# A change to a kernel

A Trainium2 kernel in raw Bass. Each change is traced through the code before it is run; then its result is given, and at the end why.

## The inputs

From the reference program:

~~~python
kernel_name = 'mk_xattn_ffn_d4_seqx_r4_756ab0'
~~~

The reference program's inputs, by name, type and shape:

~~~text
x: float32 [16, 256, 256]
ctx_2048: float32 [16, 256, 512]
itok_Bx1_68_817: int32 [16, 1]
mask_BxS2_if0: int32 [16, 256]
mask_BxS2_ik0: int32 [16, 256]
mask_BxS2_fk1: float32 [16, 256]
L0_xattn_b: float32 [256]
L0_ffn_router_w: float32 [256, 8]
L0_ffn_w1: float32 [8, 256, 1024]
L0_ffn_w2: float32 [8, 1024, 256]
L0_ffn_bias: float32 [1, 1, 256]
L1_xattn_W_in: float32 [256, 256]
L1_xattn_b_in: float32 [256]
L1_xattn_g_res: float32 [256]
L1_xattn_g_init: float32 [512]
L1_ffn_gate_w: float32 [8, 256]
L1_ffn_w_gate: float32 [8, 256, 352]
L1_ffn_w_up: float32 [8, 256, 352]
L1_ffn_w_down: float32 [8, 352, 256]
L1_ffn_sw_gate: float32 [256, 352]
L1_ffn_sw_up: float32 [256, 352]
L1_ffn_sw_down: float32 [352, 256]
L1_ffn_shared_gate_w: float32 [1, 256]
L2_xattn_b: float32 [1]
L2_ffn_n1_w: float32 [256]
L2_ffn_n2_w: float32 [256]
L2_ffn_wq: float32 [256, 256]
L2_ffn_wk: float32 [256, 256]
L2_ffn_wv: float32 [256, 256]
L2_ffn_wo: float32 [256, 256]
L2_ffn_qn_w: float32 [16]
L2_ffn_kn_w: float32 [16]
L2_ffn_gate_w: float32 [4, 256]
L2_ffn_e0_up: float32 [512, 256]
L2_ffn_e0_down: float32 [256, 512]
L2_ffn_e1_w1: float32 [512, 256]
L2_ffn_e1_w2: float32 [512, 256]
L2_ffn_e1_down: float32 [256, 512]
L2_ffn_e2_l1: float32 [512, 256]
L2_ffn_e2_l2: float32 [512, 512]
L2_ffn_e2_l3: float32 [512, 512]
L2_ffn_e2_l4: float32 [256, 512]
L2_ffn_e3_down: float32 [256, 256]
L2_ffn_e3_up: float32 [512, 256]
L2_ffn_e3_out: float32 [256, 512]
L3_xattn_W_src: float32 [512, 512]
L3_xattn_b_src: float32 [512]
L3_xattn_W_tgt: float32 [256, 256]
L3_xattn_b_tgt: float32 [256]
L3_xattn_W_out: float32 [256, 512]
L3_xattn_b_out: float32 [256]
L3_ffn_weight: float32 [256, 256]
L3_ffn_bias: float32 [256]
~~~

## The kernel

This version passes the check below. Parts that the changes do not touch are left out, as marked.

~~~python
from contextlib import ExitStack
import numpy as np
import concourse.bass as bass
from concourse import mybir
P = 128
F32 = mybir.dt.float32
BF16 = mybir.dt.bfloat16
I32 = mybir.dt.int32
U32 = mybir.dt.uint32
ALU = mybir.AluOpType
ACT = mybir.ActivationFunctionType
AX = mybir.AxisListType
F16 = mybir.dt.float16
B, S, D = 16, 256, 256
DC = 512
NT = B * S // P
TB = S // P
# ... lines 18 to 48 left out
    def sb(self, name, shape, dt=F32):
        return self.stack.enter_context(self.nc.sbuf_tensor(f"{self.name}_{name}", shape, dt))
    def ps(self, name, shape=(P, 512), dt=F32):
        return self.stack.enter_context(self.nc.psum_tensor(f"{self.name}_{name}", list(shape), dt))
    def sem(self, name):
        s = self.nc.alloc_semaphore(name=f"{self.name}_{name}")
        self.sems.append(s)
        return s
def bc(ap, n):
    return ap.unsqueeze(2).to_broadcast([ap.shape[0], ap.shape[1], n])
class Norm:
# ... lines 60 to 70 left out
    def place(self, st):
# ... lines 72 to 81 left out
        if self.by_act:
            self.rooted_in = [st.sem(f"n_rooted_in{i}") for i in range(2)]
            self.turn = st.sb("n_turn", [P, NT])
# ... lines 85 to 99 left out
    def rooted(self, eng, q, which=0):
        if self.given is None:
            eng.wait_ge(self.roots[which], q + 1)
        elif q == self.NQ - 1:
# ... lines 104 to 106 left out
    def gather(self, dve, t):
        dve.wait_ge(self.stats_done, t + 1)
        self.nc.vector.bn_aggr(self.mv[:, t, :], self.stats[:, t, :]).then_inc(self.mv_done, 1)
        if t % self.GQ == self.GQ - 1:
            dve.wait_ge(self.mv_done, t + 1)
            g = slice(t + 1 - self.GQ, t + 1)
            self.nc.vector.tensor_scalar(self.sq[:, g], self.mv[:, g, 1], LN_EPS, None, ALU.add
                                         ).then_inc(self.root_in[0], 1)
    def invert(self, dve, which, q):
        if self.by_act:
            nc, g = self.nc, slice(q * self.GQ, (q + 1) * self.GQ)
            a, r, w = (self.sq, self.sq2)[which][:, g], (self.rstd, self.rstd2)[which][:, g], self.turn[:, g]
# ... lines 119 to 124 left out
    def act_root(self, act, which, q):
        if self.by_act and q < self.NQ:
            g = slice(q * self.GQ, (q + 1) * self.GQ)
# ... lines 128 to 130 left out
    def statistics(self, dve, q):
# ... lines 132 to 138 left out
        g = slice(q * self.GQ, (q + 1) * self.GQ)
# ... lines 140 to 147 left out
    def second(self, dve, q):
        if self.double:
            nc, g = self.nc, slice(q * self.GQ, (q + 1) * self.GQ)
# ... lines 151 to 155 left out
    def apply(self, dve, q):
        nc, g = self.nc, slice(q * self.GQ, (q + 1) * self.GQ)
# ... lines 158 to 161 left out
        elif self.live is not None:
# ... lines 163 to 188 left out
    def on_vector(self, dve, before=lambda dve, q: None, after=lambda dve: None):
# ... lines 190 to 229 left out
    def root(self, pool, which, q):
        if which == 0 or self.double:
            g = slice(q * self.GQ, (q + 1) * self.GQ)
            if self.given is None:
                pool.wait_ge(self.root_in[which], q + 1)
            elif which == 1:
# ... lines 236 to 239 left out
    def on_pool(self, pool, before=lambda pool, q: None):
# ... lines 241 to 292 left out
    def hi_part(self, act, n):
        act.wait_ge(self.t_turned, n + 1)
        self.nc.scalar.activation(self.turned[0][:, :, n * S:(n + 1) * S],
                                  self.ps[n % 4][:, :, :, :].rearrange("p k u q -> p k (u q)"), ACT.Copy
# ... lines 297 to 334 left out
def attention_stage(nc, g, name, heads, kv, q_res, out_res, keys=None, causal=False, clears=(), moments=None):
    dh = D // heads
    rows = 1024 // heads
    per = P // rows
    aux = 3 * dh
    vw = 2 * dh
    G = P // vw
    HALF = heads // 2
    NH = 2 * B
# ... lines 344 to 351 stand in the diff
    query_from = [0, P] if causal else [0, 0]
    t_at = [0, S]
    used = sum(key_to)
    bias = None if keys is None else g.bias[keys]
    with Stage(nc, name) as st:
        kvb = st.sb("kv", [P, 2, TB, 2 * D])
# ... lines 358 to 364 stand in the diff
        oT = [st.sb(f"oT{i}", [P, 2, S]) for i in range(2)]
        pf = [st.sb(f"pf{i}", [P, TB * S]) for i in range(NPF)]
# ... lines 367 to 378 stand in the diff
            cut, mask_set = st.sem("cut"), st.sem("mask_set")
# ... lines 380 to 386 stand in the diff
        scoredT, probs, weighed = st.sem("scoredT"), st.sem("probs"), st.sem("weighed")
        summed, o_back, o_recip = st.sem("summed"), st.sem("o_back"), st.sem("o_recip")
        o_mul, o_done = st.sem("o_mul"), st.sem("o_done")
        if moments is not None:
            moments.place(st)
        if clears:
            per_step = [c.shape[0] // B // P for c in clears]
            zeros = st.sb("zeros", [P, max(per_step), 2 * D], F16)
            zeros_set = st.sem("zeros_set")
            cleared = [st.sem(f"cleared{i}") for i in range(len(clears))]
        n_consts = 3 + (1 if bias else 0)
        all_consts = n_consts + (2 if bias else 1)
        def slots():
            for j in range(-6, NH + 5):
                for i in range(HALF):
                    yield j, i, j * HALF + i
        def words(v):
            return v[:, :, :, :].rearrange("p t h r -> p (t h r)").bitcast(F32)
# ... lines 405 to 410 stand in the diff
                        if b >= 2:
                            sp.wait_ge(v_set, b - 1)
                        sp.dma_start(kvb[:, b % 2, :, :], kv[b, :, :].rearrange("(t p) d -> p t d", p=P)
                                     ).then_inc(kv_in[b % 2], 16)
# ... lines 415 to 419 left out
                            sp.dma_start(c[b * m * P:(b + 1) * m * P, :].rearrange("(p r) d -> p r d", p=P),
                                         zeros[:, 0:m, :]).then_inc(done, 16)
                    h = j - 1
                    if i == COPY_AT and 0 <= h < NH:
# ... lines 424 to 431 stand in the diff
            def _(pool):
                nc.gpsimd.memset(words(ks[0]), 0.0).then_inc(consts, 1)
                nc.gpsimd.tensor_copy(ident_h[:, :], g.ident[:, :]).then_inc(consts, 1)
                pool.wait_ge(consts, 1)
                nc.gpsimd.memset(ks[0][:, :, :, aux + 2:aux + 3], -1.0).then_inc(consts, 1)
                if bias:
                    pool.wait_ge(blank, 1)
                    nc.gpsimd.memset(qs[0][:, :, :, aux:aux + 2], 1.0).then_inc(consts, 1)
                def stack(b, part):
# ... lines 441 to 443 left out
                    sq, sk = qs[b % 2], ks[b % 2]
                    if part == 0:
                        pool.wait_ge(kv_in[b % 2], (b // 2 + 1) * 16)
                        if b == 0:
                            pool.wait_ge(consts, n_consts)
                        elif b == 1:
                            pool.wait_ge(blank, 3)
                            nc.gpsimd.memset(ks[1][:, :, :, aux + 2:aux + 3], -1.0).then_inc(consts, 1)
# ... lines 452 to 458 stand in the diff
                        nc.gpsimd.tensor_copy(sk[:, :, :, 0:dh], k).then_inc(k_hi, 1)
                        if bias:
                            for r in range(2):
                                nc.gpsimd.tensor_copy(
                                    sk[:, :, :, aux + r],
                                    bias[r][:, b * TB:(b + 1) * TB].unsqueeze(2).to_broadcast([P, TB, heads]))
                    elif part == 2:
# ... lines 466 to 468 left out
                    elif part == 3:
                        nc.gpsimd.tensor_copy(sk[:, :, :, 2 * dh:3 * dh], sk[:, :, :, 0:dh])
                    elif part == 4:
# ... lines 472 to 474 left out
                    elif part == 5:
                        nc.gpsimd.tensor_tensor(out=sk[:, :, :, dh:2 * dh], in0=k, in1=sk[:, :, :, 0:dh],
                                                op=ALU.subtract).then_inc(stacked, 1)
# ... lines 478 to 498 left out
                for j, i, n in slots():
                    b = (j + 4) // 2
                    if not causal and i == 0 and j % 2 == 0 and 0 <= b < B:
                        for part in range(7):
                            stack(b, part)
                    if causal and 0 <= n - LAG < N:
                        cut_late(n - LAG)
                    part = (j % 2 * HALF + i) // 2
                    if causal and i % 2 == 0 and part < 7 and 0 <= b < B:
                        stack(b, part)
                        if b == 0 and part == 6:
                            make_mask()
                    if i == HALF - 1 and out_res is None and 0 <= j - 4 < NH:
# ... lines 512 to 516 left out
            @block.tensor
            def _(pe):
                pe.wait_ge(consts, n_consts)
                def score(n, u):
                    h = n // HALF
# ... lines 522 to 533 stand in the diff
                def scoreT(n, u):
                    h = n // HALF
                    j, r0 = n % HALF // per, n % per * rows
                    if u == 0:
                        if n % HALF == 0:
                            pe.wait_ge(nm_in[h % 2], (h // 2 + 1) * 16 * per)
                        if n >= 2:
# ... lines 541 to 547 stand in the diff
                    h, b = w // 2, w // 4
                    if c == 0:
                        pe.wait_ge(cut if causal else probs, (w + 1) * G)
                        if w % 4 == 0:
                            pe.wait_ge(v_set, b + 1)
                        if w % 2 == 0 and h >= 2:
                            pe.wait_ge(o_mul, h - 1)
                    for lane in range(G):
                        n = w * G + lane
                        m = pe.matmul(O_ps[h % 2][lane * vw:(lane + 1) * vw, w % 2, query_from[c]:S],
                                      va[b % VR][:, c, n % heads, :],
                                      pf[n % NPF][:, t_at[c]:t_at[c] + S - query_from[c]],
# ... lines 560 to 593 stand in the diff
                    for s in range(2):
                        for u in range(TB):
                            m = pe.transpose(B_ps[h % 2][:, s * TB + u, :], oT[h % 2][:, s, u * P:u * P + P],
                                             g.ident[:, :])
                    m.then_inc(o_back, 1)
                for j, i, n in slots():
                    for u in range(TB):
                        if 0 <= n < N:
                            score(n, u)
                        if 0 <= n - LAG < N:
                            scoreT(n - LAG, u)
                    for c in range(TB):
                        w = n - LAG - G - 1 - c * APART
                        if w % G == 0 and 0 <= w < N:
                            weigh(w // G, c)
                    if i == BACK_AT and 0 <= j - 4 < NH:
# ... lines 610 to 625 stand in the diff
                    if h >= 2:
                        act.wait_ge(o_back, h - 1)
                    nc.scalar.activation(oT[h % 2][:, :, :], O_ps[h % 2][:, :, :], ACT.Copy).then_inc(summed, 1)
                def exps(n):
                    act.wait_ge(scoredT, n + 1)
                    if n >= NPF:
# ... lines 632 to 639 stand in the diff
                        exps(n - LAG)
            @block.vector
            def _(dve):
                nc.vector.memset(words(qs[0]), 0.0).then_inc(blank, 1)
                dve.wait_ge(blank, 1)
                first = q_res[:, 0:TB, :].rearrange("p t (h d) -> p t h d", d=dh)
                nc.vector.tensor_copy(qs[0][:, :, :, 0:dh], first).then_inc(q_first, 1)
                nc.vector.memset(words(ks[1]), 0.0).then_inc(blank, 1)
                dve.wait_ge(q_first, 1)
                nc.vector.tensor_copy(qs[0][:, :, :, dh:2 * dh], qs[0][:, :, :, 0:dh])
                nc.vector.tensor_tensor(qs[0][:, :, :, 2 * dh:3 * dh], first, qs[0][:, :, :, 0:dh], ALU.subtract
                                        ).then_inc(q_first, 1)
                nc.vector.memset(words(qs[1]), 0.0).then_inc(blank, 1)
                for v in va:
# ... lines 654 to 672 stand in the diff
                        if n >= 2:
                            dve.wait_ge(maxed, n - 1)
                        for u in range(TB):
                            m = nc.vector.tensor_tensor_reduce(
                                masked[n % 2][u][:, 0:key_to[u]], ps[:, s_at[u]:s_at[u] + key_to[u]],
                                mq[:, S - key_to[u]:S], 1.0, -3.0e38, ALU.add, ALU.max, mx[h % 2][:, u, i:i + 1])
                    else:
                        m = nc.vector.tensor_reduce(mx[h % 2][:, :, i], ps[:, :].rearrange("p (u k) -> p u k", u=TB),
                                                    AX.X, ALU.max)
                    m.then_inc(maxed, 1)
                def copy_max(h):
# ... lines 684 to 690 stand in the diff
                    sums = B_ps[h % 2].rearrange("p s (g e) -> p s g e", e=vw)
                    dve.wait_ge(o_back, h + 1)
                    if h:
                        dve.wait_ge(o_mul, h)
# ... lines 695 to 708 left out
                def stat_at(j):
                    b = (j - 6) // 2
                    if heads == 8:
                        return {2: (b, 0), 3: (b, 1)} if j % 2 == 0 else {}
                    if j == NH + 4:
# ... lines 714 to 721 stand in the diff
                        divide(j - 4)
                    if 0 <= n < N:
                        maxima(n)
                    if i == DIV_AT and heads == 16 and 0 <= j - 4 < NH:
# ... lines 726 to 817 left out
def turn_stage(nc, g, name, src, hi, lo, fetch=()):
    with Stage(nc, name) as st:
        ps = [st.ps(f"ps{i}", [P, KD, TB, P]) for i in range(4)]
        turned, hi_done, lo_done = st.sem("turned"), st.sem("hi_done"), st.sem("lo_done")
        fetched = st.sem("fetched")
        with nc.Block() as block:
# ... lines 824 to 839 left out
            def _(act):
                for n in range(NT // TB):
                    act.wait_ge(turned, n + 1)
                    nc.scalar.activation(hi[:, :, n * S:(n + 1) * S],
                                         ps[n % 4][:, :, :, :].rearrange("p k u q -> p k (u q)"), ACT.Copy
# ... lines 845 to 852 left out
def route_stage(nc, g, name, hi, lo, w, experts, c, kind, shared=False, to=None):
    E = experts
    n_cols = E + (1 if shared else 0)
    with Stage(nc, name) as st:
        wh, wl = st.sb("wh", [P, KD, n_cols], F16), st.sb("wl", [P, KD, n_cols], F16)
# ... lines 858 to 875 left out
        consts, step = st.sem("consts"), st.sem("step")
        w_split, logits, exp_in, exps = st.sem("w_split"), st.sem("logits"), st.sem("exp_in"), st.sem("exps")
        oh_done, ranks = st.sem("oh_done"), st.sem("ranks")
        with nc.Block() as block:
            @block.gpsimd
            def _(pool):
                nc.gpsimd.iota(order_i[:, :], pattern=[[-1, E]], base=E, channel_multiplier=0).then_inc(consts, 1)
                nc.gpsimd.memset(ones_b[:, :], 1.0).then_inc(consts, 1)
                nc.gpsimd.memset(zero[:, :], 1.0).then_inc(consts, 1)
                nc.gpsimd.iota(block_i[:, :], pattern=[[1, BLOCKS]], base=0, channel_multiplier=0
                               ).then_inc(consts, 1)
                nc.gpsimd.iota(lane_i[:, :], pattern=[[1, 1]], base=0, channel_multiplier=1).then_inc(consts, 1)
                pool.wait_ge(consts, 5)
                nc.gpsimd.affine_select(out=before_b[:, :], in_=ones_b[:, :], compare_op=ALU.is_gt, fill=0.0,
                                        base=0, pattern=[[1, P]], channel_multiplier=-1).then_inc(consts, 1)
                nc.gpsimd.tensor_copy(order[:, :], order_i[:, :]).then_inc(consts, 1)
                nc.gpsimd.tensor_copy(block_no[:, :], block_i[:, :]).then_inc(consts, 1)
                nc.gpsimd.tensor_copy(lane[:, :], lane_i[:, :]).then_inc(consts, 1)
            @block.tensor
            def _(pe):
# ... lines 896 to 904 left out
                if to is not None:
                    pe.wait_ge(consts, 9)
# ... lines 907 to 918 left out
            def _(dve):
# ... lines 920 to 941 left out
                dve.wait_ge(consts, 9)
# ... lines 943 to 1029 left out
class Layer:
    def __init__(self, fin, fout, func, gated=False):
        self.kt = [(k, min(P, fin - k)) for k in range(0, fin, P)]
        self.chunks = [(f, min(P, fout - f)) for f in range(0, fout, P)]
        self.fin, self.fout, self.func, self.gated = fin, fout, func, gated
class Expert:
    def __init__(self, hidden, fout_from, loads):
# ... lines 1037 to 1044 left out
        self.n_chunks = 2 * sum(len(l.chunks) for l in hidden)
        self.n_units = 2 * (len(hidden) + 1)
class Unit:
    def __init__(self, n, i, l, a, at, ready, free):
        self.n, self.i, self.l, self.a = n, i, l, a
        self.at, self.ready, self.free = at, ready, free
class Piece:
    def __init__(self, mat, slot, n, src, dst, cols, rows):
        self.mat, self.slot, self.n = mat, slot, n
        self.src, self.dst, self.cols, self.rows = src, dst, cols, rows
def experts_stage(nc, g, name, hi, lo, c, experts, rows_out=None, packed=None, send=None, bias=None, moments=None, pack=None, pour=None, raw=None):
# ... lines 1056 to 1065 left out
    RING = 4 if packed is None else 6
# ... lines 1067 to 1074 left out
    for first in range(0, NE, 1 if packed is None else 2):
        ex = experts[first]
        for i in range(NPAIR):
            split_to = {}
            for l in range(len(ex.hidden) + 1):
                for a in range(2):
# ... lines 1081 to 1085 left out
                    if l < len(ex.hidden):
                        lay = ex.hidden[l]
                        plan.append(Unit(n, i, l, a, chunk, ready, reads_of.get(key)))
                        for _ in lay.chunks:
                            wide = 2 if lay.gated and packed is None else 1
                            if bank + wide > 4:
                                bank = 0
                            used = list(range(bank, bank + wide))
                            bank = (bank + wide) % 4
# ... lines 1095 to 1110 left out
    for n, ex in enumerate(experts):
        at = 0
        for rows_, width in ex.mats if packed is None else ():
            full, rest = rows_ // P * width, rows_ % P
            slot = at_stage % NSTG
            for p in range(0, full, CUT):
                pieces.append(Piece(at_stage, slot, n, p, at + p, min(CUT, full - p), P))
            if rest:
                pieces.append(Piece(at_stage, slot, n, full, at + full, width, rest))
# ... lines 1120 to 1122 left out
            at += full + (width if rest else 0)
# ... lines 1124 to 1126 left out
    of_expert = [[k for k, p in enumerate(pieces) if p.n == n] for n in range(NE)] + [[]]
    with Stage(nc, name) as st:
        w_all = [st.sb(f"w{i}", [P, 2 * v], F16) for i, v in enumerate(cols)]
# ... lines 1130 to 1135 left out
        hh = [[st.sb(f"hh{a}{i}", [P, FT, gn], F16) for i in range(n_hbuf)] for a in range(2)]
        hl = [[st.sb(f"hl{a}{i}", [P, FT, gn], F16) for i in range(n_hbuf)] for a in range(2)]
# ... lines 1138 to 1141 left out
        if not by_pe:
            Y = [st.ps(f"Y{i}") for i in range(gt)]
            xT = [st.sb(f"xT{i}", [P, 2, KD, gn], F16) for i in range(RING if by_dma else 0)]
        else:
            pairs = [st.ps(f"Y{i}") for i in range(2)]
            Y = [pairs[u % 2][:, u // 2 * D:(u // 2 + 1) * D] for u in range(gt)]
            T = [st.ps(f"T{i}", [P, 2, KD, 2, P], F16) for i in range(2)]
            rb = [st.sb(f"rb{i}", [P, gt, 2 * D], F16) for i in range(RING)]
            xT = [st.sb(f"xT{i}", [P, 2, KD, gn], F16) for i in range(2)]
            ident_h = st.sb("ident_h", [P, P], F16)
# ... lines 1152 to 1170 left out
        for un in plan:
            ex = experts[un.n]
            if un.l < len(ex.hidden):
                for _ in ex.hidden[un.l].chunks:
# ... lines 1175 to 1190 left out
        with nc.Block() as block:
            @block.sync
            def _(sp):
                def load(n):
                    ex = experts[n]
                    for m, (a, b) in enumerate(ex.mats):
# ... lines 1197 to 1208 left out
                def store(n):
                    for a in range(2) if packed is None else (n % 2,):
                        at = n * tiles + (a * gt if packed is None else 0)
                        sp.wait_ge(added, at + gt)
                        sp.dma_start(rows_out[at * P:(at + gt) * P, :].rearrange("(t p) d -> p t d", p=P),
# ... lines 1214 to 1228 left out
                for n in range(NE):
# ... lines 1230 to 1233 left out
                    elif n == 0:
# ... lines 1235 to 1256 left out
            def _(pool):
                if by_pe:
                    nc.gpsimd.tensor_copy(ident_h[:, :], g.ident[:, :]).then_inc(ident_set, 1)
# ... lines 1260 to 1286 left out
            def _(pe):
                def turn(b):
                    if not by_pe or b >= BLKS:
                        return
                    pe.wait_ge(rows_in[b % RING], (b // RING + 1) * 16)
                    for j in range(HALVES):
                        h = b * HALVES + j
                        if h >= 2:
                            pe.wait_ge(copied, h - 1)
                        for r in range(2):
                            for k in range(KD):
                                for u in range(2):
                                    m = pe.transpose(T[h % 2][:, r, k, u, :],
                                                     rb[b % RING][:, 2 * j + u, r * D + k * P:r * D + (k + 1) * P],
                                                     ident_h[:, :])
                        m.then_inc(turned, 1)
                if by_pe:
                    pe.wait_ge(ident_set, 1)
                turn(0)
                turn(1)
                for un in plan:
                    ex, par, a = experts[un.n], un.n % NW, un.a
                    lay, m0 = layer_of(un), first_of_layer(ex, un.l)
                    if un.i == 0 and (a == 0 or packed is not None):
# ... lines 1311 to 1313 left out
                        elif un.l == 0:
# ... lines 1315 to 1317 left out
                    if un.l < len(ex.hidden):
# ... lines 1319 to 1325 left out
                        for f, (f0, fn) in enumerate(lay.chunks):
                            q = un.at + f
# ... lines 1328 to 1332 left out
                            for v, bank in enumerate(pair_of(q, lay)):
                                at, wd = place(ex, m0 + v), ex.mats[m0 + v][1]
                                k_all, done = 3 * len(lay.kt), 0
                                for W, x_hi in ((wh, True), (wh, False), (wl, True)):
                                    for k, (k0, kn) in enumerate(lay.kt):
                                        if un.l:
                                            X = (hh if x_hi else hl)[a][(un.l - 1) % n_hbuf][0:kn, k, :]
                                        elif raw is not None:
# ... lines 1341 to 1343 left out
                                        mm = pe.matmul(bank[0:fn, :],
                                                       W[par][0:kn, at + k * wd + f0:at + k * wd + f0 + fn], X,
# ... lines 1346 to 1348 left out
                    else:
                        at, wd = place(ex, m0), ex.mats[-1][1]
                        for u in range(gt):
                            t = un.at + u
# ... lines 1353 to 1355 left out
                            for W, x_hi in ((wh, True), (wh, False), (wl, True)):
                                for k, (k0, kn) in enumerate(lay.kt):
                                    X = (hh if x_hi else hl)[a][(un.l - 1) % n_hbuf]
                                    mm = pe.matmul(Y[u][:, 0:wd], X[0:kn, k, u * P:u * P + P],
                                                   W[par][0:kn, at + k * wd:at + (k + 1) * wd],
# ... lines 1361 to 1363 left out
                    turn(next_block(un))
            @block.scalar
            def _(act):
                def convert(k):
# ... lines 1368 to 1371 left out
                    nc.scalar.activation(wh[p.n % 2][0:p.rows, p.dst:p.dst + p.cols],
                                         wf[p.slot][0:p.rows, p.src:p.src + p.cols], ACT.Copy, scale=WS
                                         ).then_inc(w_hi, 1)
                def copy(b):
                    if not by_pe or b >= BLKS:
                        return
                    for j in range(HALVES):
                        h = b * HALVES + j
                        act.wait_ge(turned, h + 1)
                        nc.scalar.activation(xT[b % 2][:, :, :, j * 2 * P:(j + 1) * 2 * P],
                                             T[h % 2][:, :, :, :, :].rearrange("p r k u q -> p r k (u q)"), ACT.Copy
# ... lines 1383 to 1407 left out
            def _(dve):
# ... lines 1409 to 1419 left out
                for un in plan:
# ... lines 1421 to 1438 left out
                    for u in range(gt):
# ... lines 1440 to 1445 left out
                        else:
                            row = t - un.n * tiles
                            if pour is not None and un.n == 0:
                                dve.wait_ge(poured, row + 1)
# ... lines 1450 to 1511 left out
def linear_stage(nc, g, name, parts, cols, post, held, gained=False, begin=None, prepare=None, finish=None, moments=None):
    wf, gain_sb, vec = held
    KT = sum(w for _, _, w in parts)
    with Stage(nc, name) as st:
        wh, wl = st.sb("wh", [P, KT, cols], F16), st.sb("wl", [P, KT, cols], F16)
        ps = [st.ps(f"ps{i}") for i in range(4)]
# ... lines 1518 to 1521 left out
        with nc.Block() as block:
            @block.scalar
            def _(act):
                if gained:
                    act.wait_ge(w_scaled, KT)
                nc.scalar.activation(wh[:, :, :], wf[:, :, :], ACT.Copy, scale=WS).then_inc(w_hi, 1)
# ... lines 1528 to 1539 left out
            def _(pe):
                pe.wait_ge(w_lo, 1)
                for t in range(NT):
                    if t >= 4:
                        pe.wait_ge(posted, t - 3)
                    q, total, at = 0, 3 * KT, 0
# ... lines 1546 to 1577 left out
def ready(st, mats, gain=None, vector=None, cols=None):
    rows = sum(m.shape[0] for m in mats)
    a, b = cols or (0, mats[0].shape[1])
    wf = st.sb("ready_w", [P, rows // P, b - a])
    fetch, at = [], 0
# ... lines 1583 to 1598 left out
class Depool:
    RING, GROUP = 8, 2
    def __init__(self, g, ctx, lens, gain, bias, out):
        self.g, self.ctx, self.lens_in, self.gain_src, self.bias_src, self.out = g, ctx, lens, gain, bias, out
    def place(self, st):
# ... lines 1604 to 1606 left out
        self.row_i, self.row = st.sb("p_row_i", [P, S], I32), st.sb("p_row", [P, S])
# ... lines 1608 to 1627 left out
        self.loaded, self.consts, self.step0 = st.sem("p_loaded"), st.sem("p_consts"), st.sem("p_step0")
# ... lines 1629 to 1655 left out
    def begin_pool(self, pool):
        nc = self.g.nc
        nc.gpsimd.iota(self.row_i[:, :], pattern=[[1, S]], base=0, channel_multiplier=0).then_inc(self.consts, 1)
        nc.gpsimd.iota(self.pos_i[:, :], pattern=[[P, TB]], base=0, channel_multiplier=1).then_inc(self.consts, 1)
        nc.gpsimd.memset(self.eye2[:, :, :], 0.0).then_inc(self.consts, 1)
        pool.wait_ge(self.consts, 3)
        nc.gpsimd.affine_select(out=self.eye2[:, :, :], in_=self.eye2[:, :, :], compare_op=ALU.not_equal, fill=1.0,
                                base=0, pattern=[[P, TB], [-1, S]], channel_multiplier=1).then_inc(self.consts, 1)
# ... lines 1664 to 1733 left out
    def begin_vector(self, dve):
# ... lines 1735 to 1753 left out
        dve.wait_ge(self.consts, 4)
        nc.vector.tensor_copy(self.row[:, :], self.row_i[:, :]).then_inc(self.step0, 1)
# ... lines 1756 to 1803 left out
def qkv_stage(nc, g, name, hi, lo, wf, q_gain, k_gain, q, k_rows, kv, xin):
    HEADS, dh, QT, QN, AHEAD = 16, D // 16, 4, NT // 4, 3
    scale = dh ** -0.5
    with Stage(nc, name) as st:
# ... lines 1808 to 1822 left out
        with nc.Block() as block:
            @block.sync
            def _(sp):
# ... lines 1826 to 1828 left out
                rows = kv.rearrange("b (u p) n -> (b u) p n", p=P)
# ... lines 1830 to 1834 left out
                for t in range(NT):
                    sp.wait_ge(v_left, t + 1)
                    sp.dma_start(rows[t, :, D:2 * D], vb[t % 4][:, :]).then_inc(v_kept[t % 4], 16)
# ... lines 1838 to 1863 left out
            def _(act):
                nc.scalar.activation(wh[:, :, :], wf[:, :, :], ACT.Copy, scale=WS).then_inc(w_hi, 1)
# ... lines 1866 to 1947 left out
def fp8_stage(nc, g, io, xn, out):
    GQ = 8
    with Stage(nc, "fp8") as st:
        wf, wq = st.sb("wf", [P, KD, D]), st.sb("wq", [P, KD, D], BF16)
        bias = st.sb("bias", [P, D])
        mx, amax, am = (st.sb(n, [P, 2]) for n in ("mx", "amax", "am"))
        scl, inv, left, part, am_hi, am_lo, s_hi, s_lo = (st.sb(n, [P, 2]) for n in (
# ... lines 1955 to 1964 left out
        loaded, maxed, all_max, ident_set = st.sem("loaded"), st.sem("maxed"), st.sem("all_max"), st.sem("ident_set")
# ... lines 1966 to 1968 left out
        pick, rows = st.sb("pick", [P, P], BF16), st.sb("rows", [P, D], BF16)
# ... lines 1970 to 1972 left out
        with nc.Block() as block:
# ... lines 1974 to 1984 left out
            def _(pool):
                nc.gpsimd.tensor_copy(ident_b[:, :], g.ident[:, :]).then_inc(ident_set, 1)
                nc.gpsimd.memset(pick[:, :], 0.0).then_inc(row_set, 1)
                nc.gpsimd.memset(rows[:, :], 0.0).then_inc(row_set, 1)
# ... lines 1989 to 1992 left out
                pool.wait_ge(maxed, 2)
# ... lines 1994 to 1996 left out
            def _(dve):
# ... lines 1998 to 2002 left out
                nc.vector.tensor_reduce(mx[:, 0:1], xn[:, :, :].rearrange("p t d -> p (t d)"), AX.X, ALU.max,
                                        apply_absolute_value=True).then_inc(maxed, 1)
                dve.wait_ge(loaded, 32)
                nc.vector.tensor_reduce(mx[:, 1:2], wf[:, :, :].rearrange("p t d -> p (t d)"), AX.X, ALU.max,
                                        apply_absolute_value=True).then_inc(maxed, 1)
# ... lines 2008 to 2033 left out
                for r in range(3):
                    at = slice(32 * r, 32 * r + 1)
# ... lines 2036 to 2081 left out
            def _(act):
# ... lines 2083 to 2090 left out
                for t in range(NT):
# ... lines 2092 to 2096 left out
                    nc.scalar.activation(xqT[t % 2][:, :, :], T[t % 2][:, :, :], ACT.Copy).then_inc(copied, 1)
# ... lines 2098 to 2107 left out
        self.xn, self.to, self.rows = xn, to, rows
# ... lines 2109 to 2205 left out
class Project:
    RING = 4
    def __init__(self, ctx, w, bias, out, mask):
        self.ctx, self.w, self.bias, self.out, self.mask = ctx, w, bias, out, mask
    def place(self, st, g):
        KC, N = DC // P, 2 * D
# ... lines 2212 to 2249 left out
    def on_tensor(self, pe):
        KC, N = DC // P, 2 * D
        def turn(t):
            if t % TB == 0:
                pe.wait_ge(self.ctx_in[t // TB % 3], (t // TB // 3 + 1) * 16)
            if t >= 2:
                pe.wait_ge(self.hi_done, t - 1)
                pe.wait_ge(self.lo_done, t - 1)
            for k in range(KC):
                m = pe.transpose(self.T[t % 2][:, k, :], self.cb[t // TB % 3][:, t % TB, k * P:k * P + P],
                                 self.g.ident[:, :])
            m.then_inc(self.turned, 1)
# ... lines 2262 to 2278 left out
    def on_scalar(self, act):
        nc = self.g.nc
        act.wait_ge(self.w_in, 16)
        nc.scalar.activation(self.wh[:, :, :], self.wf[:, :, :], ACT.Copy, scale=WS).then_inc(self.w_hi, 1)
        act.wait_ge(self.b_in, 32)
        nc.scalar.activation(self.bh[:, :], self.bf[:, :], ACT.Copy, scale=WS).then_inc(self.w_hi, 1)
# ... lines 2285 to 2318 left out
def combine_stage(nc, g, name, to, rows, norm, project=None, fetch=()):
# ... lines 2320 to 2399 left out
class Pack:
# ... lines 2401 to 2424 left out
        for (a, b), at, load in zip(self.mats, self.places, self.loads):
# ... lines 2426 to 2431 left out
    def store(self, sp, e):
        sp.wait_ge(self.w_lo, e + 1)
        at = (self.first + e) * P
        sp.dma_start(self.packed[at:at + P, :], self.wp[e % 2][:, :]).then_inc(self.stored[e % 2], 16)
# ... lines 2436 to 2462 left out
def router_columns(st, router, shared=None):
# ... lines 2464 to 2469 left out
def capacity_layer(nc, g, io, deps):
    n_rows, rows = g.rows0.shape[0], g.rows0
# ... lines 2472 to 2488 left out
def gated_layer(nc, g, io):
    n_rows, rows = g.rows1.shape[0], g.rows1
# ... lines 2491 to 2509 left out
def self_layer(nc, g, io):
    MASKED = 64
    kv = nc.dram_tensor("self_kv", (B, S, 2 * D), F32).ap()
# ... lines 2513 to 2585 left out
def build(nc, io, out):
    g = Shared()
    with Stage(nc, "all") as st:
# ... lines 2589 to 2596 left out
        g.rows0 = nc.dram_tensor("rows0", (2 * E0 * CAP, 2 * D), F16).ap()
        g.rows1 = nc.dram_tensor("rows1", (BLOCKS * BT, 2 * D), F16).ap()
        g.packed = nc.dram_tensor("packed", (E1 * P, 2 * sum(-(-a // P) * b for a, b in GATED_MATS)), F16).ap()
# ... lines 2600 to 2669 left out
~~~

## The check

Each version is built for the chip and then run in the instruction-level simulator with its race detector on. The run must end, and the outputs must be finite and agree with the reference within bounds. A version can fail by a data race, a semaphore race, a deadlock, NaN or inf, wrong values, a read of memory that it has not written, or a refusal by the build. The simulator fills memory that was never written with NaN and refuses most reads of bytes that still belong to an earlier tile.

## Change 1, to the kernel above

~~~diff
--- before.py
+++ after.py
@@ -344,8 +344,13 @@
     N = B * heads
     LAG = heads + 1
     RING, VR, NPF = 6, 5, 3 * G
-    BACK_AT, MAX_AT, TURN_Q_AT, TURN_K_AT = (1, 2, 5, 7) if heads == 16 else (1, 1, 3, 3)
-    COPY_AT, DIV_AT, KEYS_AT, SUM_AT = (3, 2, 1, 5) if heads == 16 else (2, 3, 1, 3)
+    wide = heads == 16
+    SB = 3 if wide else 2
+    BACK_AT, MAX_AT, TURN_Q_AT, TURN_K_AT = (1, 2, 4, (5, 7)) if wide else (1, 1, 3, (3,))
+    COPY_AT, DIV_AT, KEYS_AT, SUM_AT = (3, 2, ((2, 6), (1, 1)), 5) if wide else (2, 3, ((1, 1),), 3)
+    PARTS = len(TURN_K_AT)
+    QP = 1 if wide else 2
+    CP = 4 // PARTS
     APART = G // 2 if heads == 16 else 0
     key_to = [P, S] if causal else [S, S]
     s_at = [0, key_to[0]]
@@ -358,7 +363,7 @@
         qs = [st.sb(f"qs{i}", [P, TB, heads, rows], F16) for i in range(2)]
         ks = [st.sb(f"ks{i}", [P, TB, heads, rows], F16) for i in range(2)]
         va = [st.sb(f"va{r}", [P, TB, heads, vw]) for r in range(VR)]
-        qT = [st.sb(f"qT{i}", [P, 4, S], F16) for i in range(RING)]
+        qT = [st.sb(f"qT{i}", [P, 8, S], F16) for i in range(RING // 2)]
         kT = [st.sb(f"kT{i}", [P, 4, S], F16) for i in range(RING)]
         mx = [st.sb(f"mx{i}", [P, TB, HALF], F16) for i in range(2)]
         nmT = [st.sb(f"nmT{i}", [HALF, S], F16) for i in range(2)]
@@ -367,12 +372,12 @@
         rs = st.sb("rs", [P, 2 * TB, G])
         on = [st.sb(f"on{i}", [P, 2, TB, P // 2]) for i in range(2)]
         ident_h = st.sb("ident_h", [P, P], F16)
-        S_ps = [st.ps(f"S{i}") for i in range(2)]
+        S_ps = [st.ps(f"S{i}") for i in range(SB)]
         ST_ps = [st.ps(f"ST{i}") for i in range(2)]
         O_ps = [st.ps(f"O{i}", [P, 2, S]) for i in range(2)]
         B_ps = [o[:, :, :].rearrange("p s (u q) -> p (s u) q", u=TB) for o in O_ps]
-        MH_ps = [st.ps(f"M{i}", [P, 8, P], F16) for i in range(2)]
-        N_ps = MH_ps[0]
+        K_ps = st.ps("K", [P, 6 if wide else 8, P], F16)
+        N_ps = K_ps[0:HALF, 4:6, :] if wide else st.ps("N", [HALF, TB, P], F16)[:, :, :]
         if causal:
             mq = st.sb("mq", [P, S])
             masked = [[st.sb(f"masked{i}{u}", [P, S]) for u in range(TB)] for i in range(2)]
@@ -380,7 +385,8 @@
         kv_in = [st.sem(f"kv_in{i}") for i in range(2)]
         consts, v_ones, blank, q_first = st.sem("consts"), st.sem("v_ones"), st.sem("blank"), st.sem("q_first")
         k_hi, v_set, stacked = st.sem("k_hi"), st.sem("v_set"), st.sem("stacked")
-        chunks, q_turned, k_turned = st.sem("chunks"), st.sem("q_turned"), st.sem("k_turned")
+        chunks, k_turned = st.sem("chunks"), st.sem("k_turned")
+        q_in = [st.sem(f"q_in{i}") for i in range(2)]
         scored, maxed = st.sem("scored"), st.sem("maxed")
         nm_turned, nm_rows = st.sem("nm_turned"), st.sem("nm_rows")
         nm_in = [st.sem(f"nm_in{i}") for i in range(2)]
@@ -405,6 +411,25 @@
         with nc.Block() as block:
             @block.sync
             def _(sp):
+                def turn_queries(b, a):
+                    if a == 0:
+                        sp.wait_ge(stacked, b + 1)
+                    if a == 0 and b == 0:
+                        sp.wait_ge(q_first, 2)
+                        sp.wait_ge(consts, n_consts)
+                    elif a == 0 and b == 1:
+                        sp.wait_ge(consts, all_consts)
+                    elif a == 0:
+                        sp.wait_ge(q_in[b % 2], b // 2 * 32 * QP)
+                    else:
+                        sp.wait_ge(q_in[b % 2], b // 2 * 32 * QP + 32)
+                    if a == 0 and b >= RING // 2:
+                        sp.wait_ge(scoredT, (b - RING // 2 + 1) * heads)
+                    v = qs[b % 2][:, :, :, :].rearrange("p t h r -> p t (h r)")
+                    c = slice(a * 8 // QP, (a + 1) * 8 // QP)
+                    for u in range(TB):
+                        sp.dma_start_transpose(qT[b % (RING // 2)][:, c, u * P:u * P + P],
+                                               v[:, u, c.start * P:c.stop * P]).then_inc(q_in[b % 2], 16)
                 for j, i, n in slots():
                     b = (j + 6) // 2
                     if i == 0 and j % 2 == 0 and 0 <= b < B:
@@ -424,8 +449,11 @@
                         sp.wait_ge(nm_rows, h + 1)
                         for a in range(per):
                             row = a * rows + aux + 2
-                            sp.dma_start(qT[h % RING][row:row + 1, 0:HALF // per, :], nmT[h % 2][a:HALF:per, :]
-                                         ).then_inc(nm_in[h % 2], 16)
+                            c0 = h % 2 * 4
+                            sp.dma_start(qT[h // 2 % (RING // 2)][row:row + 1, c0:c0 + HALF // per, :],
+                                         nmT[h % 2][a:HALF:per, :]).then_inc(nm_in[h % 2], 16)
+                    if i == TURN_Q_AT and 0 <= j + 2 < NH and j % 2 < QP:
+                        turn_queries((j + 2) // 2, j % 2)
                 for i in range(len(clears)):
                     sp.wait_ge(cleared[i], 16 * B)
             @block.gpsimd
@@ -452,7 +480,8 @@
                             if bias:
                                 nc.gpsimd.memset(qs[1][:, :, :, aux:aux + 2], 1.0).then_inc(consts, 1)
                         else:
-                            pool.wait_ge(chunks, 4 * (b - 1))
+                            pool.wait_ge(chunks, 2 * PARTS * (b - 1))
+                            pool.wait_ge(q_in[b % 2], b // 2 * 32 * QP)
                         if b:
                             nc.gpsimd.tensor_copy(sq[:, :, :, 0:dh], q).then_inc(k_hi, 1)
                     elif part == 1:
@@ -522,12 +551,13 @@
                     j, r0 = n % HALF // per, n % per * rows
                     if u == 0:
                         if n % HALF == 0:
-                            pe.wait_ge(q_turned, h + 1)
-                            pe.wait_ge(k_turned, h + 1)
-                        if n >= 2:
-                            pe.wait_ge(maxed, n - 1)
-                    m = pe.matmul(S_ps[n % 2][:, s_at[u]:s_at[u] + key_to[u]],
-                                  qT[h % RING][r0:r0 + rows, j, u * P:u * P + P],
+                            b = h // 2
+                            pe.wait_ge(q_in[b % 2], b // 2 * 32 * QP + 32 * min(h % 2 + 1, QP))
+                            pe.wait_ge(k_turned, (h + 1) * PARTS)
+                        if n >= SB:
+                            pe.wait_ge(maxed, n - SB + 1)
+                    m = pe.matmul(S_ps[n % SB][:, s_at[u]:s_at[u] + key_to[u]],
+                                  qT[h // 2 % (RING // 2)][r0:r0 + rows, h % 2 * 4 + j, u * P:u * P + P],
                                   kT[h % RING][r0:r0 + rows, j, 0:key_to[u]], start=True, stop=True)
                     if u == TB - 1:
                         m.then_inc(scored, 1)
@@ -541,7 +571,7 @@
                             pe.wait_ge(probs, n - 1)
                     m = pe.matmul(ST_ps[n % 2][:, t_at[u]:t_at[u] + S - query_from[u]],
                                   kT[h % RING][r0:r0 + rows, j, u * P:u * P + P],
-                                  qT[h % RING][r0:r0 + rows, j, query_from[u]:S], start=True, stop=True)
+                                  qT[h // 2 % (RING // 2)][r0:r0 + rows, h % 2 * 4 + j, query_from[u]:S], start=True, stop=True)
                     if u == TB - 1:
                         m.then_inc(scoredT, 1)
                 def weigh(w, c):
@@ -560,34 +590,25 @@
                                       start=(c == 0), stop=(c == TB - 1))
                     if c == TB - 1:
                         m.then_inc(weighed, 1)
-                def turn(h, i):
-                    v = (qs, ks)[i][h // 2 % 2][:, :, :, :].rearrange("p t h r -> p t (h r)")
-                    for c in range(4):
-                        for u in range(TB):
-                            j = h % 2 * 4 + c
-                            m = pe.transpose(MH_ps[i][:, c * TB + u, :], v[:, u, j * P:j * P + P], ident_h[:, :])
-                    m.then_inc(chunks, 1)
-                def turn_queries(h):
+                def turn_keys(h, part):
                     b = h // 2
                     pe.wait_ge(stacked, b + 1)
-                    if b == 0:
-                        pe.wait_ge(q_first, 2)
-                    elif b == 1:
+                    if b == 1:
                         pe.wait_ge(consts, all_consts)
-                    if h >= 3:
-                        pe.wait_ge(nm_rows, h - 2)
-                    if h:
-                        pe.wait_ge(q_turned, h)
-                    turn(h, 0)
-                def turn_keys(h):
-                    if h:
-                        pe.wait_ge(k_turned, h)
-                    turn(h, 1)
+                    if h or part:
+                        pe.wait_ge(k_turned, h * PARTS + part)
+                    v = ks[b % 2][:, :, :, :].rearrange("p t h r -> p t (h r)")
+                    for c in range(CP):
+                        for u in range(TB):
+                            j = h % 2 * 4 + part * CP + c
+                            m = pe.transpose(K_ps[:, c * TB + u, :], v[:, u, j * P:j * P + P], ident_h[:, :])
+                    m.then_inc(chunks, 1)
                 def turn_max(h):
                     pe.wait_ge(maxed, (h + 1) * HALF)
-                    pe.wait_ge(q_turned, min(h + 3, NH))
+                    if h:
+                        pe.wait_ge(nm_rows, h)
                     for u in range(TB):
-                        m = pe.transpose(N_ps[0:HALF, u, :], mx[h % 2][:, u, :], ident_h[:, :])
+                        m = pe.transpose(N_ps[:, u, :], mx[h % 2][:, u, :], ident_h[:, :])
                     m.then_inc(nm_turned, 1)
                 def turn_back(h):
                     pe.wait_ge(summed, h + 1)
@@ -610,16 +631,16 @@
                         turn_back(j - 4)
                     if i == MAX_AT and 0 <= j - 1 < NH:
                         turn_max(j - 1)
-                    if i == TURN_Q_AT and 0 <= j + 2 < NH:
-                        turn_queries(j + 2)
-                    if i == TURN_K_AT and 0 <= j + 2 < NH:
-                        turn_keys(j + 2)
+                    if i in TURN_K_AT and 0 <= j + 2 < NH:
+                        turn_keys(j + 2, TURN_K_AT.index(i))
             @block.scalar
             def _(act):
-                def copy_keys(h):
-                    act.wait_ge(chunks, 2 * h + 2)
-                    nc.scalar.activation(kT[h % RING][:, :, :],
-                                         MH_ps[1][:, :, :].rearrange("p (c u) q -> p c (u q)", c=4), ACT.Copy
+                def copy_keys(h, part):
+                    act.wait_ge(chunks, h * PARTS + part + 1)
+                    if h >= RING and part == 0:
+                        act.wait_ge(scoredT, (h - RING + 1) * HALF)
+                    nc.scalar.activation(kT[h % RING][:, part * CP:(part + 1) * CP, :],
+                                         K_ps[:, 0:CP * TB, :].rearrange("p (c u) q -> p c (u q)", c=CP), ACT.Copy
                                          ).then_inc(k_turned, 1)
                 def copy_sums(h):
                     act.wait_ge(weighed, 2 * h + 2)
@@ -632,8 +653,9 @@
                         act.wait_ge(weighed, (n - NPF) // G + 1)
                     nc.scalar.activation(pf[n % NPF][:, 0:used], ST_ps[n % 2][:, 0:used], ACT.Exp).then_inc(probs, 1)
                 for j, i, n in slots():
-                    if i == KEYS_AT and 0 <= j + 1 < NH:
-                        copy_keys(j + 1)
+                    for part, (ahead, at) in enumerate(KEYS_AT):
+                        if i == at and 0 <= j + ahead < NH:
+                            copy_keys(j + ahead, part)
                     if i == SUM_AT and 0 <= j - 3 < NH:
                         copy_sums(j - 3)
                     if 0 <= n - LAG < N:
@@ -654,19 +676,12 @@
                     nc.vector.memset(v[:, :, :, :], 1.0).then_inc(v_ones, 1)
                 if clears:
                     nc.vector.memset(zeros[:, :, :], 0.0).then_inc(zeros_set, 1)
-                def copy_queries(h):
-                    dve.wait_ge(chunks, 2 * h + 1)
-                    if h >= RING:
-                        dve.wait_ge(scoredT, (h - RING + 1) * HALF)
-                    nc.vector.tensor_copy(qT[h % RING][:, :, :],
-                                          MH_ps[0][:, :, :].rearrange("p (c u) q -> p c (u q)", c=4)
-                                          ).then_inc(q_turned, 1)
                 def maxima(n):
                     h, i = n // HALF, n % HALF
                     dve.wait_ge(scored, n + 1)
                     if i == 0 and h >= 2:
                         dve.wait_ge(nm_turned, h - 1)
-                    ps = S_ps[n % 2]
+                    ps = S_ps[n % SB]
                     if causal:
                         if n == 0:
                             dve.wait_ge(mask_set, 2)
@@ -684,7 +699,7 @@
                     dve.wait_ge(nm_turned, h + 1)
                     if h >= 2:
                         dve.wait_ge(nm_in[h % 2], h // 2 * 16 * per)
-                    nc.vector.tensor_copy(nmT[h % 2][:, :], N_ps[0:HALF, 0:TB, :].rearrange("p u q -> p (u q)")
+                    nc.vector.tensor_copy(nmT[h % 2][:, :], N_ps.rearrange("p u q -> p (u q)")
                                           ).then_inc(nm_rows, 1)
                 def divide(h):
                     b = h // 2
@@ -714,8 +729,6 @@
                         return {5: (b, 0), 6: (b, 1)}
                     return {5: (b, j % 2)}
                 for j, i, n in slots():
-                    if i == 0 and 0 <= j + 1 < NH:
-                        copy_queries(j + 1)
                     if i == COPY_AT and 0 <= j - 1 < NH:
                         copy_max(j - 1)
                     if i == DIV_AT and heads == 8 and 0 <= j - 4 < NH:
~~~

### Trace

1. Hunks in order.
- Constants: new `wide`, `SB` (3 or 2), `PARTS` (2 or 1), `QP` (1 or 2), `CP` (2 or 4); `TURN_K_AT` and `KEYS_AT` become tuples.
- `qT`: three buffers [P, 8, S], one per batch, same bytes.
- PSUM: `S_ps` gets `SB` banks; `MH_ps` gives way to `K_ps`; `N_ps` is `K_ps[0:HALF, 4:6, :]` if wide, else its own tensor.
- `q_turned` goes, `q_in[0..1]` comes.
- SP: `turn_queries` with `dma_start_transpose` from `qs` into `qT`.
- SP: nm row DMA re-indexed; call of `turn_queries`.
- Pool: `chunks` wait rescaled, `q_in` wait added.
- PE `score`, `scoreT`: new waits and indices.
- PE: `turn_queries` removed, `turn_keys` split in parts, `turn_max` waits on `nm_rows`.
- ACT `copy_keys(h, part)` with a `scoredT` wait, and its schedule.
- DVE: `copy_queries` removed, `S_ps[n % SB]`, `copy_max` reads `N_ps`.

2. PSUM space. Wide: S 3, ST 2, O 2, K 6×128×2 = 1536 B, one bank: 8 banks. Seven full banks take 14336 B, so K starts on a bank edge and ends at 15872 of 16384. Narrow: S 2, ST 2, O 2, K 2048 B, N 512 B: 8 banks, N alone in the last. Both fit.

3. Legality of the DMA transpose. It is issued from SP, F16, SBUF destination, 128 partitions, column offsets of 256 B. That meets the constraints in the Trainium skill, "DMA: Bandwidth & Descriptors". Wide: source [128, 1024], destination [128, 8, 128]. Narrow: [128, 512] into [128, 4, 128]. Only one transposing stream is printed. The Trainium skill does not say whether a 3-D destination is accepted.

4. `q_in` counts. Each call issues TB = 2 DMAs, +32. Wide: `j % 2 < 1`, b = (j+2)//2, j = -2..28, b = 0..15. Batch 2 waits `q_in[0] >= 32` before issue, so only one batch is in flight. PE waits b//2×32 + 32: b=0 gives 32, b=2 gives 64, b=15 gives 256 on `q_in[1]`, eight batches × 32. Narrow: a=0 waits b//2×64, a=1 waits b//2×64+32; PE h=0 waits 32, h=1 waits 64. Could a=1 completions fill the wait for 32? SP issues a=1 only after `q_in >= 32`. Pool at b=2 waits 32×QP, the whole of batch 0. All waits fall on full totals.

5. `qs` and `qT` hazards. Writers of `qs`: `stacked >= b+1`, `q_first >= 2`, `consts` move from PE to SP unchanged. Pool parts 2, 4, 6 are left out. Reuse of `qs[b%2]`: the Pool `q_in` wait. Reuse of `qT[b%3]`: `scoredT >= (b-2)*heads` covers every reader of batch b-3; narrow a=1 follows on SP behind that wait. The nm row DMA into half h waits `nm_rows >= h+1`, which follows `nm_turned`, `maxed`, `scored` and PE's `q_in` wait for h, so the transpose has landed. Narrow a=1 of batch b issues at j=2b-1, its nm DMA at j=2b+2. These close.

6. Deadlock check, wide. SP at (j=2b-2, i=4) needs `scoredT >= (b-2)*16`: n' = 16b-33 is issued at slot 16b-16, which is (2b-2, i=0). It needs `nm_in` of h=2b-5, sent at (2b-4, i=3), earlier on SP. No cycle. Narrow: n' = 8b-17 at slot 8b-8, again (2b-2, 0). ACT: part 0 copy at (h-2, 6) lets PE part 1 at (h-2, 7) go; part 1 copy at (h-1, 1). The `scoredT >= (h-5)*8` wait refers to slot 8h-24, before 8h-10. Pool `chunks >= 4(b-1)` equals all parts of batch b-2. No hang shows.

7. `K_ps` columns 0:4 and `kT`. `turn_keys` waits `k_turned >= h*PARTS+part`, the previous copy. `copy_keys` waits `chunks >= h*PARTS+part+1`. `score` waits `(h+1)*PARTS`. Byte ordering holds. `S_ps` with three banks: `maxed >= n-2` frees bank n%3.

8. Bank sharing, wide. `K_ps[:, 0:4]` and `N_ps` lie in one bank; `N_ps` is partitions 0..7, quadrant 0, which the key region also covers. The Trainium skill, "PSUM — Partial Sum Buffer", states that two engines on one bank × quadrant collide even on disjoint columns, reads against reads included. Four users in round j:
- ACT i=1: reads keys (j+1, part 1).
- PE i=2: `turn_max(j-1)` writes N.
- DVE i=3: `copy_max(j-1)` reads N.
- PE i=5, 7: writes keys (j+2); ACT i=6 reads part 0.

9. Is `turn_max(j-1)` ordered after ACT's read at (j, 1)? Its waits are `maxed >= j*8` and `nm_rows >= j-1`, both from DVE. PE's `k_turned` waits so far: `score` at (j, 0) needs (j+1)×2, the copies through (j, part 1); `turn_keys(j+1, 1)` at (j-1, 7) needed 2j+3, through (j+1, part 0). Copy (j+1, part 1) is count 2j+4, first awaited at (j, 5). Indirectly through `probs`: `scoreT(n')` at slot n = 8j+2 has n' = n-17 and waits `probs >= n'-1`, exps(n'-2), ACT slot 8j, before the copy at 8j+1. `weigh` at slot n: vw = 32, G = 4, w = n-22-2c; w%4 = 0 at i=2 for c=0, w = 8j-20, waits for (w//4+1)×4 = 8j-16 exps, the last n' = 8j-17, ACT slot 8j. Again before the copy; with `causal` it is `cut`, no later. `turn_back` waits `summed` from (j-1, 5). First case j=1: `turn_max(0)` against `copy_keys(2, 1)`. Nothing orders the PE write and the ACT read.

10. Is DVE's read of N ordered before PE's key write at (j, 5)? The old `turn_queries` waited `nm_rows >= h-2` before writing the bank shared with N; that wait is removed and `turn_keys` has none. Indirectly: `copy_max(j-1)` precedes `maxima(8j+3)` on DVE. `score` at slot 8j+5 waits `maxed >= 8j+3`, maxima through 8j+2 only. With SB = 2 it would have reached 8j+3. `weigh`'s `o_mul >= h-1` wait at i=2 refers to an earlier round. `scoreT`'s `nm_in` wait at (j, 1) is for half j-2. So `turn_keys(j+2, 0)` can write while DVE reads N. The part 1 write at i=7 follows `maxed >= 8j+5` and is ordered.

11. Are the calls wide? The call sites are left out; `qkv_stage` has `HEADS` = 16 and `self_layer` holds `self_kv`, which points to a 16-head call. In the narrow case N has its own bank, and `nm_rows >= h` with `nm_turned` orders it fully.

12. Weighing. Semaphore counts, space and byte-level hazards close. The unordered same-bank pairs of steps 9 and 10 rest on printed lines and recur each round from j=1 in the wide stage; the bytes are disjoint, but they still count as PSUM bank conflicts. A refusal of the 3-D transpose destination would come earlier but has no printed support. The forecast is a data race, PE's `turn_max` write against ACT's `copy_keys` read in the `K_ps` bank.

Verdict before the run: it fails with a data race (chance of passing: 24 in 100).

### Result

The version failed with a data race.

~~~text
PsumBankConflict: PSUM bank conflict (core 0): PE WRITE(l0a_K) and the earlier Activation READ(l0a_K) both use PSUM bank 7, partitions 0-31, and nothing orders them: the earlier instruction is Activation instruction #27 and engine PE is only synchronized with Activation instructions through #26.
Prior Instruction I-3827 : ACT Activation wait:S[l0a_chunks]>=6 out=[dt.float16@l0a_kT2_set+512:[[1024, 128], [1, 512]]] in=[dt.float16@l0a_K_set:[[768, 128], [1, 512]], 0, 1, 0] func=ActivationFunctionType.Copy  update:S[l0a_k_turned]++1
Current Instruction I-963 :  PE Matmult wait:S[l0a_maxed]>=8 out=[dt.float16@l0a_K_set+512:[[768, 8], [1, 128]]] in=[dt.float16@l0a_ident_h_set:[[128, 128], [1, 128]], dt.float16@l0a_mx0_set:[[16, 128], [1, 8]]] start_tensor_calc=True stop_tensor_calc=True is_transpose=True tile_size=(128, 32) tile_position=(0, 0) 
~~~

## Trying a fix

Step 9 found it. `turn_max(0)` writes `N_ps`, columns 4:6 of `l0a_K`, behind `l0a_maxed` >= 8, while instruction #27 (`chunks` >= 6, into `kT2` + 512) is `copy_keys(2, 1)`; PE is synchronised only through #26. Step 10's unordered pair in the same bank needs its own wait.

~~~diff
--- before.py
+++ after.py
@@ -596,4 +596,6 @@
                     if b == 1:
                         pe.wait_ge(consts, all_consts)
+                    if wide and h >= 3:
+                        pe.wait_ge(nm_rows, h - 2)
                     if h or part:
                         pe.wait_ge(k_turned, h * PARTS + part)
@@ -608,4 +610,6 @@
                     if h:
                         pe.wait_ge(nm_rows, h)
+                    if wide:
+                        pe.wait_ge(k_turned, min(h + 3, NH) * PARTS)
                     for u in range(TB):
                         m = pe.transpose(N_ps[:, u, :], mx[h % 2][:, u, :], ident_h[:, :])
~~~

`turn_max(0)` now waits for `k_turned` >= 6, which counts `copy_keys(2, 1)`; `min` caps the last waits at 64, the total. `turn_keys(j + 2, 0)` waits for `copy_max(j - 1)`. Both awaited instructions depend only on PE work issued earlier, so no cycle shows. The ACT and DVE reads of the bank become ordered through PE. The remaining risk is a later fault in the transposed queries or in left-out lines, hidden so far by this early stop. Chance of passing: 80 in 100.

The patched version passed the check.

The run confirms that the two waits together clear the check; neither was tested alone, and the patched version was not run on a chip. The patch cures the fault: the PE write now comes after the ACT read, and the next key write after `copy_max`. For part 1 the added `nm_rows` wait repeats part 0's, so that branch could be limited to `part == 0`. The three `S_ps` banks and the transposing DMAs stay.

## Why change 1 failed

The Trainium skill, "PSUM — Partial Sum Buffer", gives the rule: two engines must be ordered per bank and quadrant, not per address. Before the change the keys had their own bank, `MH_ps[1]`. In `MH_ps[0]`, `turn_max` waited on `q_turned` for the other reader, and `turn_queries` on `nm_rows`.

That page says a chip raises `PSUM_COLLISION` when the two accesses overlap in time, and that a colliding reader mostly gets wrong data.

The trace in hindsight. Step 9 decided it and named the reported pair.

Step 10 has one false line: "`weigh`'s `o_mul >= h-1` wait at i=2". At i=2 `weigh` gets (8j-20)//4 = 2j-5, which is odd, so `w % 2 == 0` fails; the wait falls at i=6, index 2j-4, after the key write at i=5. The step's conclusion stands, though no run reported that pair; the patched version orders it.

In step 4, "only one batch is in flight" holds per semaphore only: batches 0 and 1 use different `q_in` semaphores and may be in flight together. The counts stand.

Step 11 inferred a 16-head call from left-out call sites; the message settles it, since `l0a_K` has rows of 768 = 6×128 elements. Step 3's doubt is settled too: the patched version builds and passes with the 3-D transpose destination.

To carry over. When a change packs two PSUM buffers into one bank, check that every two accesses by different engines to that bank and quadrant are ordered, directly or through another engine, even on disjoint columns, and check that the waits which guarded the old shared bank were carried over to the new users.
